# A change to a kernel

A Trainium2 kernel in raw Bass. Each change is traced through the code before it is run; then its result is given, and at the end why.

## The inputs

From the reference program:

~~~python
kernel_name = 'mk_adaln_attn_ffn_d1_seqx_r4_ed4c62'
~~~

The reference program's inputs, by name, type and shape:

~~~text
x: float32 [128, 64, 1024]
itok_B_0_15: int32 [128]
L0_cond_weights: float32 [16, 64, 64]
L0_attn_Wqkv: float32 [1024, 768]
L0_attn_bqkv: float32 [768]
L0_attn_Wo: float32 [256, 1024]
L0_attn_bo: float32 [1024]
L0_cond2_weight: float32 [16, 1024, 1024]
L0_ffn_W: float32 [1024, 1024]
L0_ffn_b: float32 [1024]
L0_ffn_A: float32 [64, 1024]
L0_ffn_B: float32 [1024, 64]
L0_ffn_gate_w: float32 [4, 1024]
L0_ffn_gate_b: float32 [4]
~~~

## The kernel

This version passes the check below. Parts that the changes do not touch are left out, as marked.

~~~python
from contextlib import ExitStack
import concourse.bass as bass
from concourse import mybir
F32, F16, I32 = mybir.dt.float32, mybir.dt.float16, mybir.dt.int32
ALU = mybir.AluOpType
ACT = mybir.ActivationFunctionType
AX = mybir.AxisListType
P = 128
S = 64
T = 1024
K = T // P
DH = 256
NC = 16
R = 64
RANKS = (8, 16, 32, 64)
G4 = len(RANKS)
RG = R + G4
BT = K * S
PT2 = 2 * BT
GR = 2 * PT2
RING = 4
PART = 2
STAGE = 2
PARTS = K // PART
SX = 16.0
SZ = 4.0
SC = 16.0
SW = 256.0
SP = 256.0
SU = 32.0
SO = SZ * SU
SQ = SZ * SC
EXP_SCALE = 1.0 / (SQ * SQ * DH ** 0.5)
MASKED = -1.0e30
B_QK, B_V, B_O, B_F, NBIAS = 0, 4, 6, 14, 22
def wait(eng, sem, i, a, b):
    if isinstance(i, int):
        if a * i + b > 0:
            eng.wait_ge(sem, a * i + b)
    else:
        assert a + b > 0, "the first looped step would wait for nothing: peel it"
        eng.wait_ge(sem, a * i + b)
def build(nc, NB, x_in, ids_in, wc_in, wqkv_in, wo_in, w2_in, w_in, ag_in, bl_in, bias_in, gb_in, out, x1):
    NP = NB // 2
    GA = NP // 2
    IA = GA // 2
    NSL, GB, IB = NP, GA, IA
    assert GA % RING == 0 and NB <= P
    FA = 8 * GA
    ctx = ExitStack()
    with ctx:
        def sb(name, shape, dt):
            return ctx.enter_context(nc.sbuf_tensor(name, shape, dt))
        def sem(name):
            return ctx.enter_context(nc.semaphore(name))
# ... lines 56 to 61 left out
        NQ = 3 * DH
# ... lines 63 to 94 left out
        yh = sb("yh", [P, 2, K, 2 * P], F16)
        yl_flat = sb("yl", [P, 4 * K * P], F16)
        yl = yl_flat[:, :].rearrange("p (r k n) -> p r k n", r=2, k=K)
        gt = sb("gt", [P, RG], F32)
        gs = sb("gs", [P, 2, RG], F32)
        gb = sb("gb", [P, 2, G4], F32)
        sc = sb("sc", [P, 2, G4], F32)
        pm = sb("pm", [P, 2, 2], F32)
        m012 = sb("m012", [P, 2, 1], F32)
        m123 = sb("m123", [P, 2, 1], F32)
        mx = sb("mx", [P, 2, 1], F32)
        dd = sb("dd", [P, 2, G4], F32)
        ee = sb("ee", [P, 2, G4], F32)
        den = sb("den", [P, 2], F32)
        ptop = sb("ptop", [P, 2], F32)
        itop = sb("itop", [P, 2], F32)
        cw = sb("cw", [P, 2, G4], F32)
        mf = sb("mf", [P, 2, R], F32)
        mhl = sb("mhl", [P, 2, 2 * R], F16)
        mT = sb("mT", [P, 2 * P], F16)
        bias = sb("bias", [P, NBIAS], F32)
        biasq = sb("biasq", [P, 6], F32)
        ident = sb("ident", [P, P], F32)
        ident16 = sb("ident16", [P, P], F16)
        mask = sb("mask", [P, P], F32)
        scratch = yl_flat[:, :].bitcast(F32)
        taken = [0]
        def carve(rows_, n):
            taken[0] += n
            assert taken[0] <= 2 * K * P
            return scratch[0:rows_, taken[0] - n:taken[0]]
        idc_i = sb("idc_i", [P, 1], I32)
        idr_i = sb("idr_i", [P, NB], I32)
        cols = sb("cols", [P, 3], F32)
        idr = carve(P, NB)
        same = carve(P, NB)
        lower = carve(P, NB)
        iota_s = carve(P, NB)
        hot = carve(P, NB)
        used_b = carve(NC, P)
        rank_hot = carve(NC, NC)
        rows = carve(1, 2 * NB + 3 * NC)
        own = sb("own", [P, NC], F32)
        ones = sb("ones", [P, P], F32)
        tri = sb("tri", [NC, 2 * NC], F32)
        iota_e = sb("iota_e", [P, NC], F32)
        place = sb("place", [P, 1], F32)
        per_c = sb("per_c", [NC, 5], F32)
        rank_c = sb("rank_c", [NC, 1], F32)
        ab = sb("ab", [1, 2 * NSL], I32)
        late = sb("late", [1, 2], F32)
        order = sb("order", [1, NB + 2 * NSL + 2 * NC + 1], I32)
        SRC, WAY, NEED, LIST, THRU = 0, NB, NB + NSL, NB + 2 * NSL, NB + 2 * NSL + NC
        BEGIN = THRU + NC
        bank = [ctx.enter_context(nc.psum_tensor(f"bank{n}", [P, 512], F32)) for n in range(8)]
        zps = [[bank[0], bank[1]], [bank[2], bank[3]]]
        qkps, chps, wops = bank[4], bank[5], [bank[6], bank[7]]
        c2ps, fps, gps, trps = bank[0:4], [bank[4], bank[5]], bank[6], bank[7]
        mtps = trps[:, 0:P].bitcast(F16)
        s_ids, s_bias, s_gb = sem("ids_loaded"), sem("biases_loaded"), sem("gate_bias_loaded")
        s_x_first = sem("x_of_pair_0_loaded")
        s_pst = [sem(f"pool_stage{n}_loaded") for n in range(STAGE)]
        s_wh, s_wl = sem("weight_hi_made"), sem("weight_lo_made")
        s_pc, s_pw = sem("pool_hi_scaled"), sem("pool_part_made")
        s_cst, s_pm0, s_zero = sem("constants_made"), sem("pool_memsets"), sem("zeros_made")
        s_bq = sem("scaled_biases")
        s_sort, s_sp = sem("sort_step"), sem("sort_products")
        s_order = sem("order_ready")
        s_x = [sem("x_even_loaded"), sem("x_odd_loaded")]
        s_st = [sem("x1_even_stored"), sem("x1_odd_stored")]
        s_out = [sem("out_even_stored"), sem("out_odd_stored")]
        s_wc = [sem(f"mix{n}_loaded") for n in range(4)]
        s_xh, s_xl = sem("x_hi"), sem("x_lo")
        s_z, s_zh, s_zl = sem("z_done"), sem("z_hi"), sem("z_lo")
        s_wch, s_wcl = sem("mix_hi"), sem("mix_lo")
        s_qk, s_qkh, s_qkl = sem("qk_done"), sem("qk_hi"), sem("qk_lo")
        s_s, s_sm, s_e, s_r, s_p = sem("scores_done"), sem("scores_masked"), sem("exp_done"), sem("sum_inverted"), sem("probs_ready")
        s_t, s_pth, s_ptl = sem("probs_transposed"), sem("pt_hi"), sem("pt_lo")
        s_u, s_uh, s_ul = sem("u_done"), sem("u_hi"), sem("u_lo")
        s_o, s_oh, s_ol = sem("o_done"), sem("o_hi"), sem("o_lo")
        s_f, s_ft, s_res = sem("out_chunk_done"), sem("out_chunk_biased"), sem("out_chunk_residual")
        s_turn_sp, s_turn_dve, s_turn_pool = sem("sp_turns"), sem("dve_turns"), sem("pool_turns")
        s_c2, s_tt, s_yf, s_yh, s_yl = sem("y_set_done"), sem("y_hilo_copied"), sem("y_summed"), sem("y_hi"), sem("y_lo")
        s_g, s_gt, s_gs = sem("gate_done"), sem("gate_hilo_copied"), sem("gate_summed")
        s_chain, s_dd, s_ee, s_m = sem("gating_step"), sem("gate_shifted"), sem("gate_exp"), sem("middle_ready")
        s_mt, s_mT = sem("middle_transposed"), sem("middle_copied")
        early = w2[:, 0, :].bitcast(F32)
        chunks = []
        for k in range(K):
            chunks.append((wqkv_in[:, k * NQ:(k + 1) * NQ], early[:, k * NQ:(k + 1) * NQ], wq_h[:, k, :], wq_l[:, k, :]))
        for k in range(2):
            chunks.append((wo_in[:, k * T:(k + 1) * T], early[:, K * NQ + k * T:K * NQ + (k + 1) * T],
                           wo_h[:, k, :], wo_l[:, k, :]))
        chunks.append((ag_in.rearrange("p (k n) -> p k n", k=K), stage[:, 0, 0:K * RG].rearrange("p (k n) -> p k n", k=K),
                       ag[:, :, 0:RG], ag[:, :, RG:2 * RG]))
        chunks.append((bl_in, stage[:, 1, 0:T], bl_h[:, :], bl_l[:, :]))
        NCH = len(chunks)
        s_chunk = [sem(f"chunk{n}_loaded") for n in range(NCH)]
        def group_cols(g, lo=0, n=GR):
            return xr[:, bass.ds((g % RING) * GR + lo, n)]
        def batch_view(i, q, b):
            v = group_cols(2 * i + q // 2, (q % 2) * PT2 + b * BT, BT)
            return v.rearrange("p (k s) -> p k s", k=K)
        def split_view(q, b, half):
            return xs[:, q % 2, :, half * P + b * S:half * P + (b + 1) * S]
        def chunk_view(g, m):
            return group_cols(g).rearrange("p (b k s) -> p b k s", b=4, k=K)[:, :, m, :]
        def group_before(i, u):
            if u == 1:
                return i, 0
            return None if isinstance(i, int) and i == 0 else (i - 1, 1)
        def x_ready(eng, i, q, phase_b):
            u = (q // 2) % 2
            n = q // 4
            if phase_b:
                wait(eng, s_x[u], i, 64, 16 * IA + 64 * (n + 1))
            elif isinstance(i, int) and i == 0 and q == 0:
                eng.wait_ge(s_x_first, 16)
            else:
                wait(eng, s_x[u], i, 16, 16 * (n + 1))
        block = ctx.enter_context(nc.Block())
        @block.sync
        def _(sp):
            def load_x(i, u):
                sp.dma_start(group_cols(2 * i + u), x_in[bass.ds(2 * i + u, 1), :, :].rearrange("a p n -> (a p) n")
                             ).then_inc(s_x[u], 16)
            def load_mix(i, q):
                n = q % 4
                wait(sp, s_wcl, i, 4, q - 3)
                sp.sem_inc(s_turn_sp, 1)
                for b in range(2):
                    e = sp.value_load(idr_i[0:1, bass.ds(8 * i + 2 * q + b, 1)], min_val=0, max_val=NC - 1)
                    dst = wcf[b * S:(b + 1) * S, n, :].rearrange("p (t d) -> p t d", t=2)[:, :, b * S:(b + 1) * S]
                    src = wc_in[bass.ds(e, 1), :, :, :].rearrange("a c t d -> (a c) t d")
                    sp.dma_start(dst, src).then_inc(s_wc[n], 16)
            def load_chunk(n):
                src, dst, _, _ = chunks[n]
                sp.dma_start(dst, src).then_inc(s_chunk[n], 16)
            def store_x1(i, u):
                wait(sp, s_res, i, 16, 8 * (u + 1))
                sp.sem_inc(s_turn_sp, 1)
                sp.dma_start(x1[bass.ds(4 * (2 * i + u), 4), :, :].rearrange("b p n -> p b n"),
                             group_cols(2 * i + u).rearrange("p (b n) -> p b n", b=4)).then_inc(s_st[u], 16)
            sp.dma_start(idr_i[:, :], ids_in.to_broadcast([P, NB])).then_inc(s_ids, 16)
            sp.dma_start(idc_i[0:NB, :], ids_in.rearrange("a b -> b a")).then_inc(s_ids, 16)
            sp.dma_start(group_cols(0, 0, PT2), x_in[0, :, 0:PT2]).then_inc(s_x_first, 16)
            for n in range(2):
                load_chunk(n)
            sp.dma_start(bias[:, :], bias_in).then_inc(s_bias, 16)
            for n in range(2, 5):
                load_chunk(n)
            sp.dma_start(group_cols(0, PT2, PT2), x_in[0, :, PT2:GR]).then_inc(s_x[0], 16)
            sp.wait_ge(s_ids, 32)
            sp.wait_ge(s_zero, 1)
            load_chunk(5)
            load_mix(0, 0)
            for n in range(6, K):
                load_chunk(n)
            load_mix(0, 1)
            for n in range(K, NCH):
                load_chunk(n)
            for h in range(2):
                sp.dma_start(gb[:, h, :], gb_in.to_broadcast([P, G4])).then_inc(s_gb, 16)
            load_x(0, 1)
            def body(i, first=False, last=False):
                for u in range(2):
                    if not last:
                        wait(sp, s_st[u], i, 16, 0)
                        sp.sem_inc(s_turn_sp, 1)
                        wait(sp, s_x[u], i, 16, 16)
                        sp.sem_inc(s_turn_sp, 1)
                        load_x(i + 1, u)
                    for j in range(2):
                        q = 2 * u + j
                        if not (last and q >= 2):
                            load_mix(i, q + 2)
                    if u == 1:
                        store_x1(i, 0)
                    elif not first:
                        store_x1(i - 1, 1)
            body(0, first=True)
            with sp.Fori(1, IA - 1) as i:
                body(i)
            body(IA - 1, last=True)
            def batches(i, u):
                return [sp.value_load(order[0:1, bass.ds(SRC + 4 * (2 * i + u) + b, 1)], min_val=0, max_val=NB - 1)
                        for b in range(4)]
            def load_slots(i, u, rs):
                for b, r in enumerate(rs):
                    sp.dma_start(group_cols(2 * i + u, b * BT, BT),
                                 x1[bass.ds(r, 1), :, :].rearrange("a p n -> (a p) n")).then_inc(s_x[u], 16)
            def store_out(i, u):
                rs = batches(i, u)
                wait(sp, s_res, i, 16, FA + 8 * (u + 1))
                sp.sem_inc(s_turn_sp, 1)
                for b, r in enumerate(rs):
                    sp.dma_start(out[bass.ds(r, 1), :, :].rearrange("a p n -> (a p) n"),
                                 group_cols(2 * i + u, b * BT, BT)).then_inc(s_out[u], 16)
            sp.wait_ge(s_order, 1)
            firsts = [batches(0, u) for u in range(2)]
            begin = sp.value_load(order[0:1, BEGIN:BEGIN + 1], min_val=16 * (IA - 1), max_val=16 * (IA + 1))
            sp.wait_ge(s_st[0], 16 * IA)
            sp.wait_ge(s_st[1], begin)
            sp.sem_inc(s_turn_sp, 1)
            load_slots(0, 0, firsts[0])
            sp.wait_ge(s_st[1], 16 * (IA + 1))
            load_slots(0, 1, firsts[1])
            def body_b(i, first=False, last=False):
                for u in range(2):
                    if not last:
                        rs = batches(i + 1, u)
                        wait(sp, s_out[u], i, 64, 0)
                        sp.sem_inc(s_turn_sp, 1)
                        wait(sp, s_x[u], i, 64, 16 * IA + 64)
                        sp.sem_inc(s_turn_sp, 1)
                        load_slots(i + 1, u, rs)
                    if u == 1:
                        store_out(i, 0)
                    elif not first:
                        store_out(i - 1, 1)
            body_b(0, first=True)
            with sp.Fori(1, IB - 1) as i:
                body_b(i)
            body_b(IB - 1, last=True)
            store_out(IB - 1, 1)
            for u in range(2):
                sp.wait_ge(s_out[u], 64 * IB)
        @block.gpsimd
        def _(pool):
            pool.memset(ident[:, :], 0.0).then_inc(s_pm0, 1)
            pool.memset(ones[:, :], 1.0).then_inc(s_pm0, 1)
            pool.memset(per_c[:, 2:3], 1.0).then_inc(s_pm0, 1)
            pool.iota(cols[:, 0:1], pattern=[[0, 1]], base=0, channel_multiplier=1,
                      allow_small_or_imprecise_dtypes=True).then_inc(s_cst, 1)
            pool.iota(iota_e[:, :], pattern=[[1, NC]], base=0, channel_multiplier=0,
                      allow_small_or_imprecise_dtypes=True).then_inc(s_cst, 1)
            pool.iota(iota_s[:, :], pattern=[[1, NB]], base=0, channel_multiplier=0,
                      allow_small_or_imprecise_dtypes=True).then_inc(s_cst, 1)
            pool.iota(per_c[:, 0:1], pattern=[[0, 1]], base=0, channel_multiplier=1,
                      allow_small_or_imprecise_dtypes=True).then_inc(s_cst, 1)
            pool.wait_ge(s_pm0, 3)
            pool.affine_select(out=lower[:, :], in_=ones[:, 0:NB], compare_op=ALU.is_gt, fill=0.0, base=0,
                               pattern=[[-1, NB]], channel_multiplier=1).then_inc(s_cst, 1)
            pool.wait_ge(s_cst, 5)
            pool.affine_select(out=tri[:, 0:NC], in_=ones[0:NC, 0:NC], compare_op=ALU.is_gt, fill=0.0, base=0,
                               pattern=[[1, NC]], channel_multiplier=-1).then_inc(s_cst, 1)
            pool.wait_ge(s_cst, 6)
            pool.affine_select(out=tri[:, NC:2 * NC], in_=ones[0:NC, 0:NC], compare_op=ALU.is_ge, fill=0.0, base=0,
                               pattern=[[1, NC]], channel_multiplier=-1).then_inc(s_cst, 1)
            pool.wait_ge(s_cst, 7)
            pool.affine_select(out=ident[:, :], in_=ident[:, :], compare_op=ALU.not_equal, fill=1.0, base=0,
                               pattern=[[-1, P]], channel_multiplier=1).then_inc(s_cst, 1)
            pool.wait_ge(s_cst, 8)
            pool.tensor_copy(ident16[:, :], ident[:, :]).then_inc(s_cst, 1)
            def load(src, st):
                pool.dma_start(stage[:, st, :], src).then_inc(s_pst[st], 16)
            def split(hi, lo, t, reload):
                for k in range(PARTS):
                    st, n = stage[:, k % STAGE, :], PARTS * t + k
                    c = slice(k * PART * T, (k + 1) * PART * T)
                    pool.wait_ge(s_pst[k % STAGE], 16 * (PARTS // STAGE) * t + 16 * (k // STAGE + 1))
                    pool.sem_inc(s_turn_pool, 1)
                    pool.tensor_scalar(hi[:, c], st, SW, 1.0, ALU.mult, ALU.mult).then_inc(s_pc, 1)
                    pool.tensor_scalar(st, st, SW, 1.0, ALU.mult, ALU.mult).then_inc(s_pc, 1)
                    pool.wait_ge(s_pc, 2 * n + 2)
                    pool.tensor_tensor(lo[:, c], st, hi[:, c], ALU.subtract).then_inc(s_pw, 1)
                    pool.wait_ge(s_pw, n + 1)
                    reload(k)
            def reloader(here, after):
                def reload(k):
                    if k < PARTS - STAGE:
                        here(k + STAGE)
                    else:
                        after(k + STAGE - PARTS)
                return reload
            def load_w(k):
                load(w_in[:, k * PART * T:(k + 1) * PART * T], k % STAGE)
            def load_w2(r):
                def part(k):
                    pool.sem_inc(s_turn_pool, 1)
                    e = pool.value_load(order[0:1, bass.ds(LIST + r, 1)], min_val=0, max_val=NC - 1)
                    load(w2_in[bass.ds(e, 1), :, k * PART * T:(k + 1) * PART * T].rearrange("a p n -> (a p) n"),
                         k % STAGE)
                return part
# ... lines 379 to 383 left out
            def condition(i, b, more=True):
                r = 2 * i + b
                split(w2[:, b, 0:K * T], w2[:, b, K * T:], r + 1, reloader(load_w2(r), load_w2(r + 1) if more else lambda k: None))
            def free_buffer(i, b):
                n = pool.value_load(order[0:1, bass.ds(THRU + 2 * i + b - 2, 1)], min_val=0, max_val=NSL)
                pool.wait_ge(s_c2, 4 * n + 1)
                pool.sem_inc(s_turn_pool, 1)
            condition(0, 0)
            pool.wait_ge(s_f, FA)
# ... lines 393 to 403 left out
        def _(act):
            Copy, Iden = ACT.Copy, ACT.Identity
            act.wait_ge(s_bias, 16)
            nc.scalar.activation(biasq[:, 0:4], bias[:, B_QK:B_QK + 4], Copy, scale=SQ).then_inc(s_bq, 1)
            nc.scalar.activation(biasq[:, 4:6], bias[:, B_V:B_V + 2], Copy, scale=SO).then_inc(s_bq, 1)
            def x_hi(i, q, phase_b=False):
                x_ready(act, i, q, phase_b)
                for b in range(2):
                    last = nc.scalar.activation(split_view(q, b, 0), batch_view(i, q, b), Copy, scale=SX)
                last.then_inc(s_xh, 1)
            def mix_hi(i, q):
                wait(act, s_wc[q % 4], i, 32, 32 * (q // 4 + 1))
                wait(act, s_u, i, 4, q - 1)
                nc.scalar.activation(wch[:, q % 2, :], wcf[:, q % 4, :], Copy, scale=SC).then_inc(s_wch, 1)
            def chunk_hi(n):
                _, src, hi, _ = chunks[n]
                act.wait_ge(s_chunk[n], 16)
                nc.scalar.activation(hi, src, Copy, scale=SW).then_inc(s_wh, 1)
            x_hi(0, 0)
# ... lines 423 to 430 left out
            def out_chunks(i, u, ms, n0, scale, b0):
                for m in ms:
                    wait(act, s_f, i, 16, n0 + 8 * u + m + 1)
                    wait(act, s_res, i, 16, n0 + 8 * u + m - 1)
                    src = (wops if n0 == 0 else fps)[m % 2]
                    nc.scalar.activation(ft[:, m % 2, :], src[:, 0:2 * P], Iden, bias=bias[:, b0 + m:b0 + m + 1],
                                         scale=scale).then_inc(s_ft, 1)
            def z_hi(i, q):
                wait(act, s_z, i, 4, q + 1)
                for h in range(2):
                    e = nc.scalar.activation(zh[:, q % 2, h * 384:(h + 1) * 384], zps[q % 2][h][:, 0:384], Copy,
                                             scale=SZ / (SX * SW))
                e.then_inc(s_zh, 1)
            def a_step(i, q, last=False):
                u, j = q // 2, q % 2
                before = group_before(i, u)
                def oo(n):
                    if before:
                        out_chunks(*before, [4 * j + n], 0, 1.0 / (SO * SW), B_O)
                wait(act, s_qk, i, 4, q + 1)
                for c in range(4):
                    e = nc.scalar.activation(qkh[:, c, :], qkps[:, c * P:(c + 1) * P], Iden, bias=biasq[:, c:c + 1])
                e.then_inc(s_qkh, 1)
                if not (last and q == 3):
                    mix_hi(i, q + 1)
                oo(0)
                wait(act, s_sm, i, 4, q + 1)
                nc.scalar.activation(ex[:, :], sm[:, :], ACT.Exp, bias=soft[:, 0:1], scale=-1.0,
                                     accum_out=soft[:, 1:2]).then_inc(s_e, 1)
                if not (last and q >= 2):
                    x_hi(i, q + 2)
                oo(1)
                wait(act, s_t, i, 4, q + 1)
                nc.scalar.copy(pth[:, :], chps[:, 0:P]).then_inc(s_pth, 1)
                oo(2)
                wait(act, s_u, i, 4, q + 1)
                nc.scalar.activation(uh[:, :], chps[:, 0:P], Copy, scale=SU / (SC * SP)).then_inc(s_uh, 1)
                if not (last and q == 3):
                    z_hi(i, q + 1)
                oo(3)
                wait(act, s_o, i, 4, q + 1)
                for c in range(2):
                    e = nc.scalar.activation(oh[:, u, c, j * P:(j + 1) * P], chps[:, c * P:(c + 1) * P], Iden,
                                             bias=biasq[:, 4 + c:5 + c])
                e.then_inc(s_oh, 1)
            def a_body(i, last=False):
                for q in range(4):
                    a_step(i, q, last)
            act.wait_ge(s_bq, 2)
            z_hi(0, 0)
            for q in range(4):
                a_step(0, q)
                if q == 1:
                    chunk_hi(K + 2)
                    chunk_hi(K + 3)
            with act.Fori(1, IA - 1) as i:
                a_body(i)
            a_body(IA - 1, last=True)
            last_g = group_cols(GA - 1).rearrange("p (b n) -> p b n", b=4)
            def store_half(h):
                act.wait_ge(s_res, FA - 4 + 4 * h)
                n = slice(h * BT // 2, (h + 1) * BT // 2)
                act.dma_start(x1[NB - 4:NB, :, n].rearrange("b p n -> p b n"), last_g[:, :, n]).then_inc(s_st[1], 16)
            out_chunks(IA - 1, 1, range(6), 0, 1.0 / (SO * SW), B_O)
            store_half(0)
            out_chunks(IA - 1, 1, range(6, K), 0, 1.0 / (SO * SW), B_O)
            store_half(1)
            def y_set(i, q, t):
                wait(act, s_c2, i, 16, 4 * q + t + 2)
                wait(act, s_yf, i, 16, 4 * q + t - 1)
                src = c2ps[t][:, :].rearrange("p (m h n) -> p m h n", m=2, h=2)
                nc.scalar.activation(tt[:, t % 2, :, :], src[:, :, 1, :], Copy, scale=1.0 / SW).then_inc(s_tt, 1)
                wait(act, s_yf, i, 16, 4 * q + t + 1)
                nc.scalar.copy(yh[:, q // 2, 2 * t:2 * t + 2, (q % 2) * P:(q % 2 + 1) * P], yf[:, t % 2, :, :]).then_inc(s_yh, 1)
            def gate_copy(i, q):
                wait(act, s_g, i, 4, q + 1)
                wait(act, s_gs, i, 4, q)
                nc.scalar.copy(gt[:, :], gps[:, RG:2 * RG]).then_inc(s_gt, 1)
            def gate_exp(i, u):
                wait(act, s_dd, i, 2, u + 1)
                nc.scalar.activation(ee[:, :, :], dd[:, :, :], ACT.Exp).then_inc(s_ee, 1)
            def middle_copy(i, u):
                wait(act, s_mt, i, 2, u + 1)
                nc.scalar.copy(mT[:, :], mtps).then_inc(s_mT, 1)
            def b_step(i, q, first=False, last=False):
                u, j = q // 2, q % 2
                pi, pu = (i, 0) if u == 1 else (i - 1, 1)
                y_set(i, q, 0)
                if q > 0:
                    gate_copy(i, q - 1)
                elif not first:
                    gate_copy(i - 1, 3)
                before = not (first and u == 0)
                if j == 0 and before:
                    gate_exp(pi, pu)
                y_set(i, q, 1)
                if not (last and q == 3):
                    x_hi(i, q + 1, phase_b=True)
                y_set(i, q, 2)
                y_set(i, q, 3)
                if j == 0 and before:
                    middle_copy(pi, pu)
                if before:
                    out_chunks(pi, pu, range(4 * j, 4 * j + 4), FA, 1.0 / (SX * SW), B_F)
            def b_body(i, first=False, last=False):
                for q in range(4):
                    b_step(i, q, first, last)
            x_hi(0, 0, phase_b=True)
            b_body(0, first=True)
            with act.Fori(1, IB - 1) as i:
                b_body(i)
            b_body(IB - 1, last=True)
            gate_copy(IB - 1, 3)
            gate_exp(IB - 1, 1)
            middle_copy(IB - 1, 1)
            out_chunks(IB - 1, 1, range(K), FA, 1.0 / (SX * SW), B_F)
        @block.vector
        def _(dve):
            v = nc.vector
            v.memset(wcf[:, :, :], 0.0).then_inc(s_zero, 1)
            for a in range(2):
                for b in range(2):
                    v.memset(mask[a * S:(a + 1) * S, b * S:(b + 1) * S], 0.0 if a == b else MASKED).then_inc(s_zero, 1)
            done = [0]
            def link(ins):
                done[0] += 1
                ins.then_inc(s_sort, 1)
                dve.wait_ge(s_sort, done[0])
            dve.wait_ge(s_ids, 32)
            dve.wait_ge(s_cst, 9)
            dve.wait_ge(s_zero, 5)
            link(v.tensor_copy(cols[0:NB, 2:3], idc_i[0:NB, :]))
            link(v.tensor_copy(idr[0:NB, :], idr_i[0:NB, :]))
            link(v.tensor_scalar(own[0:NB, :], iota_e[0:NB, :], cols[0:NB, 2:3], None, ALU.is_equal))
            link(v.tensor_scalar(same[0:NB, :], idr[0:NB, :], cols[0:NB, 2:3], None, ALU.is_equal))
            link(v.tensor_tensor(same[0:NB, :], same[0:NB, :], lower[0:NB, :], ALU.mult))
            link(v.tensor_scalar(idr[0:NB, :], idr[0:NB, :], cols[0:NB, 2:3], None, ALU.is_lt))
            link(v.tensor_tensor_reduce(out=idr[0:NB, :], in0=idr[0:NB, :], in1=same[0:NB, :], scale=1.0, scalar=0.0,
                                        op0=ALU.add, op1=ALU.add, accum_out=place[0:NB, :]))
            link(v.tensor_scalar(hot[0:NB, :], iota_s[0:NB, :], place[0:NB, :], None, ALU.is_equal))
            dve.wait_ge(s_sp, 1)
            link(v.tensor_copy(per_c[:, 3:4], trps[0:NC, 0:1]))
            link(v.tensor_scalar(per_c[:, 4:5], per_c[:, 3:4], 1.0, None, ALU.min))
            link(v.tensor_scalar(used_b[:, :], ones[0:NC, :], per_c[:, 4:5], None, ALU.mult))
            dve.wait_ge(s_sp, 2)
            link(v.tensor_tensor_reduce(out=own[0:NB, :], in0=own[0:NB, :], in1=trps[0:NB, 0:NC], scale=1.0,
                                        scalar=0.0, op0=ALU.mult, op1=ALU.add, accum_out=cols[0:NB, 1:2]))
            link(v.tensor_copy(rank_c[:, :], trps[0:NC, NC:NC + 1]))
            link(v.tensor_copy(per_c[:, 1:2], trps[0:NC, NC + 1:NC + 2]))
            link(v.tensor_scalar(rank_hot[:, :], iota_e[0:NC, :], rank_c[:, :], per_c[:, 4:5], ALU.is_equal, ALU.mult))
            dve.wait_ge(s_sp, 3)
            link(v.tensor_copy(rows[:, :], trps[0:1, 0:2 * NB + 3 * NC]))
            def write_order():
                link(v.tensor_copy(order[0:1, SRC:SRC + NB], rows[:, 0:NB]))
                link(v.tensor_copy(order[0:1, LIST:LIST + NC], rows[:, 2 * NB:2 * NB + NC]))
                link(v.tensor_tensor(late[:, :], rows[:, 0:2], rows[:, 2:4], ALU.max))
                link(v.tensor_tensor(late[:, 0:1], late[:, 0:1], late[:, 1:2], ALU.max))
                link(v.tensor_scalar(late[:, 0:1], late[:, 0:1], float(NB - 4), 32.0, ALU.is_ge, ALU.mult))
                link(v.tensor_scalar(order[0:1, BEGIN:BEGIN + 1], late[:, 0:1], float(16 * (IA - 1)), None, ALU.add))
                upto = rows[:, 2 * NB + NC:2 * NB + 2 * NC]
                occurs = rows[:, 2 * NB + 2 * NC:2 * NB + 3 * NC]
                link(v.scalar_tensor_tensor(out=upto, in0=occurs, scalar=-float(NB), in1=upto, op0=ALU.mult, op1=ALU.add))
                link(v.tensor_scalar(order[0:1, THRU:THRU + NC], upto, float(NB + 1), None, ALU.add))
                link(v.tensor_scalar(order[0:1, THRU:THRU + NC], order[0:1, THRU:THRU + NC], 1, None,
                                     ALU.logical_shift_right))
                two = rows[:, NB:2 * NB].rearrange("p (s h) -> p s h", h=2)
                first, second = ab[:, 0:NSL], ab[:, NSL:2 * NSL]
                link(v.tensor_copy(first, two[:, :, 0]))
                link(v.tensor_copy(order[0:1, NEED:NEED + NSL], two[:, :, 1]))
                link(v.tensor_scalar(first, first, 1, None, ALU.bitwise_and))
                link(v.tensor_tensor(second, two[:, :, 1], two[:, :, 0], ALU.subtract))
                link(v.tensor_scalar(second, second, 1, None, ALU.logical_shift_left))
                v.tensor_tensor(order[0:1, WAY:WAY + NSL], first, second, ALU.bitwise_or).then_inc(s_order, 1)
            def x_lo(i, q, b, phase_b=False):
                x_ready(dve, i, q, phase_b)
                wait(dve, s_xh, i, 4, (NP if phase_b else 0) + q + 1)
                e = v.scalar_tensor_tensor(out=split_view(q, b, 1), in0=batch_view(i, q, b), scalar=SX,
                                           in1=split_view(q, b, 0), op0=ALU.mult, op1=ALU.subtract)
                if b == 1:
                    e.then_inc(s_xl, 1)
            def mix_lo(i, q):
                wait(dve, s_wch, i, 4, q + 1)
                v.scalar_tensor_tensor(out=wcl[:, q % 2, :], in0=wcf[:, q % 4, :], scalar=SC, in1=wch[:, q % 2, :],
                                       op0=ALU.mult, op1=ALU.subtract).then_inc(s_wcl, 1)
            def chunk_lo(n):
                _, src, hi, lo = chunks[n]
                dve.wait_ge(s_wh, n + 1)
                v.scalar_tensor_tensor(out=lo, in0=src, scalar=SW, in1=hi, op0=ALU.mult,
                                       op1=ALU.subtract).then_inc(s_wl, 1)
            for b in range(2):
                x_lo(0, 0, b)
            for n in range(K):
                chunk_lo(n)
                if n == 5:
                    mix_lo(0, 0)
                if n == 6:
                    for b in range(2):
                        x_lo(0, 1, b)
            for n in (K, K + 1):
                chunk_lo(n)
            def residual(i, u, ms, n0):
                for m in ms:
                    wait(dve, s_ft, i, 16, n0 + 8 * u + m + 1)
                    ring = chunk_view(2 * i + u, m)
                    v.tensor_tensor(ring, ft[:, m % 2, :].rearrange("p (b s) -> p b s", b=4), ring,
                                    ALU.add).then_inc(s_res, 1)
            def z_lo(i, q):
                wait(dve, s_zh, i, 4, q + 1)
                for h in range(2):
                    c = slice(h * 384, (h + 1) * 384)
                    e = v.scalar_tensor_tensor(out=zl[:, q % 2, c], in0=zps[q % 2][h][:, 0:384],
                                               scalar=SZ / (SX * SW), in1=zh[:, q % 2, c], op0=ALU.mult,
                                               op1=ALU.subtract)
                e.then_inc(s_zl, 1)
            def a_step(i, q, last=False):
                u, j = q // 2, q % 2
                before = group_before(i, u)
                def oo(n):
                    if before:
                        residual(*before, [4 * j + n], 0)
                wait(dve, s_qkh, i, 4, q + 1)
                for c in range(4):
                    e = v.scalar_tensor_tensor(out=qkl[:, c, :], in0=qkps[:, c * P:(c + 1) * P],
                                               scalar=biasq[:, c:c + 1], in1=qkh[:, c, :], op0=ALU.add,
                                               op1=ALU.subtract)
                e.then_inc(s_qkl, 1)
# ... lines 657 to 659 left out
                wait(dve, s_s, i, 4, q + 1)
                dve.sem_inc(s_turn_dve, 1)
                v.tensor_tensor_reduce(out=sm[:, :], in0=chps[:, 0:P], in1=mask[:, :], scale=-EXP_SCALE,
                                       scalar=3.0e38, op0=ALU.add, op1=ALU.min,
                                       accum_out=soft[:, 0:1]).then_inc(s_sm, 1)
                wait(dve, s_e, i, 4, q + 1)
                v.reciprocal(soft[:, 2:3], soft[:, 1:2]).then_inc(s_r, 1)
                wait(dve, s_r, i, 4, q + 1)
                v.tensor_scalar(pn[:, :], ex[:, :], soft[:, 2:3], SP, ALU.mult, ALU.mult).then_inc(s_p, 1)
                if not (last and q >= 2):
                    x_lo(i, q + 2, 0)
# ... lines 671 to 677 left out
                v.scalar_tensor_tensor(out=ul[:, :], in0=chps[:, 0:P], scalar=SU / (SC * SP), in1=uh[:, :],
                                       op0=ALU.mult, op1=ALU.subtract).then_inc(s_ul, 1)
                if not (last and q == 3):
                    z_lo(i, q + 1)
                oo(3)
                wait(dve, s_oh, i, 4, q + 1)
                for c in range(2):
                    e = v.scalar_tensor_tensor(out=ol[:, u, c, j * P:(j + 1) * P], in0=chps[:, c * P:(c + 1) * P],
                                               scalar=biasq[:, 4 + c:5 + c], in1=oh[:, u, c, j * P:(j + 1) * P],
                                               op0=ALU.add, op1=ALU.subtract)
                e.then_inc(s_ol, 1)
            def a_body(i, last=False):
                for q in range(4):
                    a_step(i, q, last)
            z_lo(0, 0)
            for q in range(4):
# ... lines 694 to 697 left out
                if q == 2:
                    write_order()
            with dve.Fori(1, IA - 1) as i:
                a_body(i)
            a_body(IA - 1, last=True)
            residual(IA - 1, 1, range(K), 0)
            dve.wait_ge(s_gb, 32)
            def y_set(i, q, t):
                wait(dve, s_yl, i, 16, 4 * q + t - 1)
                wait(dve, s_tt, i, 16, 4 * q + t + 1)
                src = c2ps[t][:, :].rearrange("p (m h n) -> p m h n", m=2, h=2)
                v.scalar_tensor_tensor(out=yf[:, t % 2, :, :], in0=src[:, :, 0, :], scalar=1.0 / SW, in1=tt[:, t % 2, :, :],
                                       op0=ALU.mult, op1=ALU.add).then_inc(s_yf, 1)
                wait(dve, s_yh, i, 16, 4 * q + t + 1)
                c = slice((q % 2) * P, (q % 2 + 1) * P)
                v.tensor_tensor(yl[:, q // 2, 2 * t:2 * t + 2, c], yf[:, t % 2, :, :], yh[:, q // 2, 2 * t:2 * t + 2, c],
                                ALU.subtract).then_inc(s_yl, 1)
            def gate_sum(i, q):
                wait(dve, s_gt, i, 4, q + 1)
                v.tensor_tensor(gs[:, q % 2, :], gps[:, 0:RG], gt[:, :], ALU.add).then_inc(s_gs, 1)
            STEPS = 12
            def gating(i, u, part):
                n = [0 if part == 1 else 5]
                def link(ins):
                    n[0] += 1
                    ins.then_inc(s_chain, 1)
                    wait(dve, s_chain, i, 2 * STEPS, u * STEPS + n[0])
                if part == 1:
                    wait(dve, s_gs, i, 4, 2 * u + 2)
                    link(v.scalar_tensor_tensor(out=sc[:, :, :], in0=gs[:, :, R:RG], scalar=1.0 / (SX * SW),
                                                in1=gb[:, :, :], op0=ALU.mult, op1=ALU.add))
                    pairs = sc[:, :, :].rearrange("p h (a b) -> p h a b", b=2)
                    link(v.tensor_tensor(pm[:, :, :], pairs[:, :, :, 0], pairs[:, :, :, 1], ALU.max))
# ... lines 731 to 741 left out
                link(v.tensor_tensor(w, ptop[:, :].rearrange("p (h a) -> p h a", a=1),
                                     itop[:, :].rearrange("p (h a) -> p h a", a=1), ALU.mult))
                v.tensor_tensor(cw[:, :, 1:2], m123[:, :, :], sc[:, :, 0:1], ALU.is_gt)
                v.tensor_tensor(cw[:, :, 2:3], pm[:, :, 1:2], pm[:, :, 0:1], ALU.is_gt)
                link(v.tensor_tensor(cw[:, :, 3:4], sc[:, :, 3:4], m012[:, :, :], ALU.is_gt))
                lo = 0
                for r, hi in enumerate(RANKS):
                    n_c = hi - lo
                    f = cw[:, :, r:r + 1].to_broadcast([P, 2, n_c])
                    e = v.scalar_tensor_tensor(out=mf[:, :, lo:hi], in0=gs[:, :, lo:hi], scalar=1.0 / SW, in1=f,
                                               op0=ALU.mult, op1=ALU.mult)
                    lo = hi
                link(e)
                v.tensor_tensor(mf[:, :, RANKS[0]:R], mf[:, :, RANKS[0]:R],
                                w.to_broadcast([P, 2, R - RANKS[0]]), ALU.mult).then_inc(s_chain, 1)
                wait(dve, s_chain, i, 2 * STEPS, (u + 1) * STEPS)
                v.tensor_copy(mhl[:, :, 0:R], mf[:, :, :]).then_inc(s_m, 1)
# ... lines 759 to 781 left out
            def b_body(i, first=False, last=False):
                for q in range(4):
                    b_step(i, q, first, last)
# ... lines 785 to 795 left out
        def _(pe):
            mm = nc.tensor.matmul
            def three(dst, pairs, first=True, last=True):
                n = len(pairs)
                for k, (ah, al, bh, bl) in enumerate(pairs):
                    mm(dst, ah, bh, start=first and k == 0, stop=False)
                    mm(dst, ah, bl, start=False, stop=False)
                    e = mm(dst, al, bh, start=False, stop=last and k == n - 1)
                return e
# ... lines 805 to 833 left out
            def out_products(i, u, ms):
                wait(pe, s_ol, i, 4, 2 * u + 2)
                for m in ms:
                    wait(pe, s_ft, i, 16, 8 * u + m - 1)
                    c = slice(m * P, (m + 1) * P)
                    three(wops[m % 2][:, 0:2 * P],
                          [(wo_h[:, d, c], wo_l[:, d, c], oh[:, u, d, :], ol[:, u, d, :]) for d in range(2)]
                          ).then_inc(s_f, 1)
            def a_step(i, q, last=False):
                u, j = q // 2, q % 2
                more = not (last and q == 3)
                zz = (lambda *ks: z_part(i, q + 1, ks)) if more else (lambda *ks: None)
                r = q % 2
                before = group_before(i, u)
                def oo(n):
                    if before:
                        out_products(*before, [4 * j + n])
# ... lines 851 to 878 left out
            def a_body(i, last=False):
                for q in range(4):
                    a_step(i, q, last)
# ... lines 882 to 887 left out
            a_step(0, 3)
            with pe.Fori(1, IA - 1) as i:
                a_body(i)
            a_body(IA - 1, last=True)
            out_products(IA - 1, 1, range(K))
            def cond_set(i, q, t, bufs):
                wait(pe, s_yf, i, 16, 4 * q + t - 3)
                x_pair = xs[:, q % 2, :, :]
                for m in range(2):
                    c = slice((2 * t + m) * P, (2 * t + m + 1) * P)
                    y_m = c2ps[t][:, m * 2 * P:(m + 1) * 2 * P]
                    n = P // len(bufs)
                    for h, b in enumerate(bufs):
                        hi = w2[:, b, 0:K * T].rearrange("p (k n) -> p k n", k=K)
                        lo = w2[:, b, K * T:].rearrange("p (k n) -> p k n", k=K)
# ... lines 903 to 910 left out
            def gate(i, q):
                u, c = q // 2, slice((q % 2) * P, (q % 2 + 1) * P)
                wait(pe, s_yl, i, 16, 4 * q + 4)
                wait(pe, s_gs, i, 4, q)
                for k in range(K):
                    mm(gps[:, 0:2 * RG], yh[:, u, k, c], ag[:, k, :], start=(k == 0), stop=False)
                for k in range(K):
                    e = mm(gps[:, 0:RG], yl[:, u, k, c], ag[:, k, 0:RG], start=False, stop=(k == K - 1))
                e.then_inc(s_g, 1)
            def transposes(i, u):
                wait(pe, s_m, i, 4, 2 * u + 2)
                for h in range(2):
                    e = nc.tensor.transpose(mtps[:, h * P:(h + 1) * P], mhl[:, h, :], ident16[:, :])
                e.then_inc(s_mt, 1)
            def ffn_main(i, u, m):
                wait(pe, s_ft, i, 16, FA + 8 * u + m - 1)
                c = slice(m * P, (m + 1) * P)
                three(fps[m % 2][:, 0:2 * P],
                      [(wf_h[:, k, c], wf_l[:, k, c], yh[:, u, k, :], yl[:, u, k, :]) for k in range(K)], last=False)
            def ffn_lora(i, u, m):
                wait(pe, s_mT, i, 2, u + 1)
                c = slice(m * P, (m + 1) * P)
                dst = fps[m % 2][:, 0:2 * P]
                mm(dst, bl_h[:, c], mT[:, :], start=False, stop=False)
                mm(dst, bl_l[0:R, c], mT[0:R, :], start=False, stop=True).then_inc(s_f, 1)
            def ffn(i, u, ms):
                for m in ms:
                    ffn_main(i, u, m)
                    ffn_lora(i, u, m)
            def b_step(i, q, first=False):
                u, j = q // 2, q % 2
                pi, pu = (i, 0) if u == 1 else (i - 1, 1)
                before = not (first and u == 0)
                way = pe.value_load(order[0:1, bass.ds(WAY + 4 * i + q, 1)], min_val=0, max_val=3)
                rank = pe.value_load(order[0:1, bass.ds(NEED + 4 * i + q, 1)], min_val=0, max_val=NC - 1)
                pe.wait_ge(s_pw, PARTS * rank + 2 * PARTS)
                wait(pe, s_xl, i, 4, NP + q + 1)
                def conditioned(*bufs):
                    cond_set(i, q, 0, bufs)
                    if q > 0:
                        gate(i, q - 1)
                    elif not first:
                        gate(i - 1, 3)
                    for t in range(1, 4):
                        cond_set(i, q, t, bufs)
# ... lines 956 to 969 left out
            def b_body(i, first=False):
                for q in range(4):
                    b_step(i, q, first)
# ... lines 973 to 975 left out
            pe.wait_ge(s_pw, PARTS)
            pe.sem_inc(s_c2, 1)
            b_body(0, first=True)
            with pe.Fori(1, IB - 1) as i:
# ... lines 980 to 988 left out
def kernel(x, itok_B_0_15, L0_cond_weights, L0_attn_Wqkv, L0_attn_bqkv, L0_attn_Wo, L0_attn_bo, L0_cond2_weight,
# ... lines 990 to 995 left out
    NB = x.shape[0]
    def chunked(w):
        return np.ascontiguousarray(w.reshape(-1, P, w.shape[1]).transpose(1, 0, 2).reshape(P, -1))
# ... lines 999 to 1016 left out
    args = {n: nc.dram_tensor(n, v.shape, mybir.dt.from_np(v.dtype), kind="ExternalInput").ap()
            for n, v in arrays.items()}
    out = nc.dram_tensor("out", [NB, P, BT], F32, kind="ExternalOutput").ap()
    x1 = nc.dram_tensor("x1", [NB, P, BT], F32, kind="Internal").ap()
    build(nc, NB, out=out, x1=x1, **args)
    r = run_bass_kernel_spmd(nc, [arrays], core_ids=[0])
    got = np.asarray(r.results[0]["out"])
    return np.ascontiguousarray(got.reshape(NB, P, K, S).transpose(0, 3, 2, 1)).reshape(NB, S, T)
~~~

## The check

Each version is built for the chip and then run in the instruction-level simulator with its race detector on. The run must end, and the outputs must be finite and agree with the reference within bounds. A version can fail by a data race, a semaphore race, a deadlock, NaN or inf, wrong values, a read of memory that it has not written, or a refusal by the build. The simulator fills memory that was never written with NaN and refuses most reads of bytes that still belong to an earlier tile.

## Change 1, to the kernel above

~~~diff
--- before.py
+++ after.py
@@ -143,7 +143,7 @@
         rank_c = sb("rank_c", [NC, 1], F32)
         ab = sb("ab", [1, 2 * NSL], I32)
         late = sb("late", [1, 2], F32)
-        order = sb("order", [1, NB + 2 * NSL + 2 * NC + 1], I32)
+        order = sb("order", [1, NB + 2 * NSL + 2 * NC + 2], I32)
         SRC, WAY, NEED, LIST, THRU = 0, NB, NB + NSL, NB + 2 * NSL, NB + 2 * NSL + NC
         BEGIN = THRU + NC
         bank = [ctx.enter_context(nc.psum_tensor(f"bank{n}", [P, 512], F32)) for n in range(8)]
@@ -292,11 +292,12 @@
                                  group_cols(2 * i + u, b * BT, BT)).then_inc(s_out[u], 16)
             sp.wait_ge(s_order, 1)
             firsts = [batches(0, u) for u in range(2)]
-            begin = sp.value_load(order[0:1, BEGIN:BEGIN + 1], min_val=16 * (IA - 1), max_val=16 * (IA + 1))
+            for u in range(2):
+                begin = sp.value_load(order[0:1, BEGIN + u:BEGIN + u + 1], min_val=16 * (IA - 1), max_val=16 * (IA + 1))
+                sp.wait_ge(s_st[u], begin)
+                sp.sem_inc(s_turn_sp, 1)
+            load_slots(0, 0, firsts[0])
             sp.wait_ge(s_st[0], 16 * IA)
-            sp.wait_ge(s_st[1], begin)
-            sp.sem_inc(s_turn_sp, 1)
-            load_slots(0, 0, firsts[0])
             sp.wait_ge(s_st[1], 16 * (IA + 1))
             load_slots(0, 1, firsts[1])
             def body_b(i, first=False, last=False):
@@ -585,8 +586,10 @@
                 link(v.tensor_copy(order[0:1, LIST:LIST + NC], rows[:, 2 * NB:2 * NB + NC]))
                 link(v.tensor_tensor(late[:, :], rows[:, 0:2], rows[:, 2:4], ALU.max))
                 link(v.tensor_tensor(late[:, 0:1], late[:, 0:1], late[:, 1:2], ALU.max))
-                link(v.tensor_scalar(late[:, 0:1], late[:, 0:1], float(NB - 4), 32.0, ALU.is_ge, ALU.mult))
-                link(v.tensor_scalar(order[0:1, BEGIN:BEGIN + 1], late[:, 0:1], float(16 * (IA - 1)), None, ALU.add))
+                for u in range(2):
+                    link(v.tensor_scalar(late[:, 1:2], late[:, 0:1], float(NB - 8), 16.0 * (u + 1), ALU.is_ge, ALU.mult))
+                    link(v.tensor_scalar(order[0:1, BEGIN + u:BEGIN + u + 1], late[:, 1:2], float(16 * (IA - 1)), None,
+                                         ALU.add))
                 upto = rows[:, 2 * NB + NC:2 * NB + 2 * NC]
                 occurs = rows[:, 2 * NB + 2 * NC:2 * NB + 3 * NC]
                 link(v.scalar_tensor_tensor(out=upto, in0=occurs, scalar=-float(NB), in1=upto, op0=ALU.mult, op1=ALU.add))
~~~

### Trace

1. The hunks, in order.
- `order` grows from `NB + 2*NSL + 2*NC + 1` to `... + 2` int32 words on one partition.
- On SP, the waits `s_st[0] >= 16*IA` and `s_st[1] >= begin` become a loop over u. It loads `order[BEGIN + u]` and waits on `s_st[u]`, with one `s_turn_sp` increment per u. `load_slots(0, 0, ...)` follows, and only then comes `s_st[0] >= 16*IA`.
- On DVE in `write_order`, two links become four. They use `late[:, 1:2]` as scratch and write `order[BEGIN]` and `order[BEGIN + 1]`, with the threshold `NB - 8`.

2. Bounds of `order`. `BEGIN = THRU + NC = NB + 2*NSL + 2*NC`. The two entries are at that index and the next, and the new width covers both. Growth is 4 bytes.

3. DVE arithmetic. `late[:, 0:1]` holds the maximum of rows 0..3 after the two unchanged max links.
- u=0: `late[:, 1:2] = (max >= NB-8) * 16`, then `order[BEGIN] = that + 16*(IA-1)`, giving `16*(IA-1)` or `16*IA`.
- u=1: the factor is 32, giving `16*(IA-1)` or `16*(IA+1)`.

Column 1 was last read by the second max, which writes column 0, so column 0 survives both trips. All values lie inside the `value_load` range `16*(IA-1)..16*(IA+1)`.

4. DVE ordering. Same-engine read-after-write on DVE needs a wait or an explicit drain; the automatic DRAIN does not make it safe, as the Trainium skill's Vector engine page states. Each new instruction is inside `link`, which increments `s_sort` and waits for `done[0]`. The u=1 overwrite of `late[:, 1:2]` therefore follows the u=0 read of it. The operands are fp32 on one partition, and the int32 output has the form used before. `s_sort` ends two higher. The printed DVE code takes the sort products before `write_order`, so those earlier counts do not shift. PE waits on `s_sort` fall in left-out lines.

5. Who makes the words before SP reads them? `s_order` is incremented by the last instruction of `write_order`, after every link has completed. SP passes `s_order >= 1` before either load. Both words are ready.

6. Totals of the store semaphores. `s_st[0]` gets 16 from `store_x1(i, 0)` for i = 0..IA-1, total `16*IA`. `s_st[1]` gets 16 from `store_x1(i-1, 1)` for i = 1..IA-1, and two `store_half` DMAs of 16 each, total `16*(IA+1)`. Every threshold is reachable. The stores depend on `s_res` from DVE and not on phase B loads, so the earlier load creates no cycle.

7. Which batches do the thresholds protect? Group g stores batches 4g..4g+3. Group GA-2 (i=IA-1, u=0) holds NB-8..NB-5, and group GA-1 holds NB-4..NB-1. If the maximum is at least NB-8, both waits are for full totals and all of `x1` is stored. If it is below NB-8, the first four slots need only groups up to GA-3, the stores with i up to IA-2 on each parity. Nominally `16*(IA-1)` on each covers them.

8. Is the ring destination free? `load_slots(0, 0)` writes group 0, slot 0. Since `GA % 4 == 0`, its last tenant is GA-4, the group (IA-2, u=0), read by `store_x1(IA-2, 0)`. That is the store that `16*(IA-1)` on `s_st[0]` names. The store possibly still in flight, GA-2, reads slot 2, and the halves read slot 3. No overlap.

9. Can the new `s_x[0]` increments disturb phase A waits? SP has already passed `s_res` for `store_x1(IA-1, 0)`, value `16*(IA-1) + 8`. That means residuals of GA-2 are done, so its x had landed and ACT and DVE had used it. The `s_x[0]` count is `16*IA` by then, the base of phase B. This closes without the removed wait.

10. Can different increments meet `s_st[0] >= 16*(IA-1)`? At i = IA-2, SP waits `16*(IA-2)` before `load_x`, then issues store (IA-2, 0). The last body skips the drain and issues store (IA-1, 0). Both add to one semaphore. The Trainium skill's DMA page says a count can be filled by a later DMA's early engines, and issue on the same queue does not order completion. So in the branch below NB-8 the value alone does not tie the wait to store (IA-2, 0).

11. The same question for the retained wait on `s_st[1]`. With `begin = 16*(IA-1)` its candidates are store (IA-2, 1) from SP and two halves from ACT. The halves wait only on `s_res`, and no printed wait drains store (IA-2, 1) first. The passing kernel therefore has this exposure already, across two queues, if its input takes the low branch. If its input instead takes the high branch (maximum at least NB-4), the new code also takes the high branch and waits for full totals. For a maximum in NB-8..NB-5 the new code is again fully drained. Only a maximum below NB-8 uses the new weak wait. There, store (IA-2, 0) is a whole group of eight residual chunks older than store (IA-1, 0), which makes mixed counts unlikely in a run.

12. Later waits. After the early load, `s_st[0] >= 16*IA` and `s_st[1] >= 16*(IA+1)` precede `load_slots(0, 1)`. Later slots may name any batch and are loaded after these totals. The final `s_out` counts do not change.

13. Weighing. Bounds, arithmetic, chain, ring slot and `s_x` all close. The riskiest access is the early read of `x1` into slot 0. It is covered by the two data-dependent thresholds, exactly when the maximum reaches NB-8 and nominally below it. The remaining fault candidate is a two-store ambiguity on `s_st[0]` (a semaphore race), possible only for some inputs and of the same kind as one the passing kernel can contain. A pass is the likelier forecast.

Verdict before the run: it passes the check (chance of passing: 69 in 100).

### Result

The version failed with a semaphore race.

~~~text
SemaphoreRace: Activation (I-2921) increments semaphore 120:x1_odd_stored from 240 to 256 and is not ordered after SP (I-698)'s wait for it >= 240, which can be met by SP (I-600) (incremented it to 240) and also by this update: on hardware the wait may pass after either.
~~~

## Trying a fix

Step 11 names this exposure on `s_st[1]` and wrongly leaves it open. SP's wait for 240 is `begin`, `16*(IA-1)`; I-600 is likely store (IA-2, 1), I-2921 a `store_half`. The removed earlier `s_st[0] >= 16*IA` had masked it. ACT is to await 240 first; step 10's pair gets the same.

~~~diff
--- before.py
+++ after.py
@@ -270,4 +270,6 @@
                             load_mix(i, q + 2)
                     if u == 1:
+                        if last:
+                            sp.wait_ge(s_st[0], 16 * (IA - 1))
                         store_x1(i, 0)
                     elif not first:
@@ -493,4 +495,5 @@
                 n = slice(h * BT // 2, (h + 1) * BT // 2)
                 act.dma_start(x1[NB - 4:NB, :, n].rearrange("b p n -> p b n"), last_g[:, :, n]).then_inc(s_st[1], 16)
+            act.wait_ge(s_st[1], 16 * (IA - 1))
             out_chunks(IA - 1, 1, range(6), 0, 1.0 / (SO * SW), B_O)
             store_half(0)
~~~

Both half stores now follow ACT's wait for 240, which only SP's stores can meet, so they come after the increments that `begin` counts. The last even store likewise follows the full count of the one before it. Both awaited stores need only older residuals, so no cycle forms, and no total changes. The remaining risk is a hidden race between the early `x1` load and a store in flight, or in left-out code. Chance of passing: 83 in 100.

The patched version passed the check.

The pass confirms that ACT's wait clears the reported race; no run tested the `s_st[0]` hunk alone, and no chip ran the version. It is a cure that keeps the early load. ACT's wait also holds back `out_chunks(IA - 1, 1, range(6), ...)`; only the half stores need it. "had masked it" is the wrong word: in its old place the `s_st[0]` wait did not hide a race but ordered SP after the older odd store, as shown below. "need only older residuals" omits SP's `s_wcl` waits.

## Why change 1 failed

An uncounted increment is safe if it is ordered after the wait, or after the increments that the wait counted. The message reports that the first order is missing. `s_res`, which was all that `store_half` waited for, gave it neither.

Before the change, SP waited for the full `s_st[0]` total first. By the Trainium skill's DMA page, each engine's strongly ordered increment follows its earlier writes. Both odd and even group stores spread 128 partitions over 16 engines on SP's queue, so that total implied the older odd store. That the detector reckons likewise is an inference.

After the change, two stores in flight on one semaphore could fill the count on a chip before the older one lands, and SP's early load could read stale `x1` if it names a batch of that older store. This was not run on one.

The trace in hindsight. Step 11 went wrong. It found the pair ("The halves wait only on `s_res`, and no printed wait drains store (IA-2, 1) first"), then excused it because the passing kernel "has this exposure already"; step 10's pair it excused because mixed counts are "unlikely in a run". The first reason is false, since the full `s_st[0]` wait stood in front of the `begin` wait there. Distance in time is not an order. It also miscounted that distance: the `s_res` thresholds of stores (IA-2, 0) and (IA-1, 0) differ by 16 chunks, not eight.

The diff moved the `s_st[0] >= 16*IA` wait from in front of the `begin` wait to after the first load. Step 9 asked what that did to `s_x`; no step asked what it did to the `s_st[1]` pair.

Step 13 then named only `s_st[0]` as the remaining candidate. The run did not report the ambiguity that step 10 suspected. The kernel before the change waits for the full `16 * IA`, and the patched version drains the older even store before it issues the last one. Steps 2 to 6 recount correctly.

To carry over. When a wait below a semaphore's final total is added or moved, or a full wait in front of it is moved away, list every DMA that can increment the semaphore by then, on every queue. For each increment that the wait does not count, look for an order after the wait or after the increments that the wait counts, or for proof from an earlier wait that the counted increments have already landed, as `s_st[0] >= 16*IA` gave here. If there is none, treat it as a race. A pass of the earlier version with the same pair does not help if the change moved the wait that gave the proof.
